# A change to a kernel

A Trainium2 kernel in raw Bass. Each change is traced through the code before it is run; then its result is given, and at the end why.

## The inputs

The reference program's inputs, by name, type and shape:

~~~text
x: float32 [384, 1024]
src: int32 [6528]
dst: int32 [6528]
edge_type_5: int32 [6528]
L0_gnn_edge_type_weights: float32 [4]
L0_gnn_wq: float32 [1024, 1024]
L0_gnn_bq: float32 [1024]
L0_gnn_wk: float32 [1024, 1024]
L0_gnn_bk: float32 [1024]
L0_gnn_wv: float32 [1024, 1024]
L0_gnn_bv: float32 [1024]
L0_gnn_wiq: float32 [1024, 1024]
L0_gnn_biq: float32 [1024]
L0_gnn_wik: float32 [1024, 1024]
L0_gnn_bik: float32 [1024]
L0_gnn_wiv: float32 [1024, 1024]
L0_gnn_biv: float32 [1024]
L0_gnn_wo: float32 [1024, 1024]
L0_gnn_bo: float32 [1024]
~~~

## The kernel

This version passes the check below. Parts that the changes do not touch are left out, as marked.

~~~python
from contextlib import ExitStack
import numpy as np
import concourse.bass as bass
from concourse import mybir
F32 = mybir.dt.float32
F32R = mybir.dt.float32r
F16 = mybir.dt.float16
BF16 = mybir.dt.bfloat16
I32 = mybir.dt.int32
ALU = mybir.AluOpType
ACT = mybir.ActivationFunctionType
P = 128
N = 384
F = 1024
H = 16
D = F // H
NT = N // P
KT = F // P
PAIRS = H // 2
E = 6528
ET = E // P
EG = 4
GROUPS = -(-ET // EG)
DST_ROW = 64
NW = 3 + 3 + 1
SLABS = NW * KT
HALF = 512
GS = F // HALF
KS = KT // GS
RAW = 3
RING = 4
AHEAD = RING - 1
HOTS = 2 * EG
EPS = 1e-5
LOW = -3.0e38
SCALE = 1.0 / float(np.sqrt(D))
EXP0 = 24
assert SCALE == 0.125 and H * D == F and ET * P == E and EXP0 + 4 * ET < 254
V0, VV0, Q0, K0, QK0, O0 = 0, KT, 2 * KT, 3 * KT, 4 * KT, 6 * KT
BQ, BK, BV, BIQ, BIK, BIV = (n * KT for n in range(6))
UNITS_FIRST = 1
UNITS_OF_SLAB = [2, 1, 2, 1, 2, 1, 2, 1]
TILES_AHEAD = 3
assert UNITS_FIRST + sum(UNITS_OF_SLAB) == GROUPS
def tiles_of(group):
    return range(group * EG, min((group + 1) * EG, ET))
def gat_kernel(nc, slabs, x, edge_cols, edge_rows, edge_weights, biases, bo, out):
    with ExitStack() as ctx:
        def sb(name, shape, dt):
            return ctx.enter_context(nc.sbuf_tensor(name, shape, dt))
        def sem(name):
            return ctx.enter_context(nc.semaphore(name))
        x_sb = sb("x_sb", [P, NT, F], F32)
        a_hi = sb("a_hi", [P, KT, N], F32R)
        a_lo = sb("a_lo", [P, KT, N], F32R)
# ... lines 56 to 64 left out
        k2_hi = sb("k2_hi", [P, 2, 2, N], F32R)
        k2_lo = sb("k2_lo", [P, 2, 2, N], F32R)
        work = sb("work", [P, NT * N + N], F32)
        prob = sb("prob", [P, 2, NT, N], F32)
# ... lines 69 to 71 left out
        bias = sb("bias", [P, 6 * KT], F32)
# ... lines 73 to 89 left out
        ew = sb("ew", [P, 4], F32)
        sp = sb("sp", [P, 5, 4], F32)
        stats = sb("stats", [P, NT, 2, 6], F32)
        mean_var = sb("mean_var", [P, NT, 2], F32)
        var_eps = sb("var_eps", [P, NT], F32)
        minus_half = sb("minus_half", [P, NT], F32)
        rstd = sb("rstd", [P, NT], F32)
        shift = sb("shift", [P, NT], F32)
# ... lines 98 to 100 left out
        row_inv = sb("row_inv", [P, 2, NT], F32)
# ... lines 102 to 108 left out
        head_out = work2[:, F:F + N]
        diag = prob[:, 0]
        pick = prob
        winner = x_sb[:, 0:2, :].rearrange("p a b -> p (a b)")[:, 0:NT * N].rearrange("p (t n) -> p t n", n=N)
        cls = x_sb[:, 1:3, :].rearrange("p a b -> p (a b)")[:, 2 * F - NT * N:].bitcast(I32).rearrange("p (t n) -> p t n", n=N)
        bank = [ctx.enter_context(nc.psum_tensor(f"bank{i}", [P, HALF], F32)) for i in range(8)]
        mask_bank = bank[0:3]
        key_bank = bank[6:8]
        h_bank = [bank[5], bank[4], bank[3]]
        tile_bank = bank[3:5]
        v2_bank = [bank[5:8], bank[0:3]]
        score_bank = bank[0:3]
        pt_bank = bank[5:8]
        pair_bank = bank[3]
        head_bank = bank[4]
        out_bank = [[bank[3], bank[0], bank[1]], [bank[2], bank[5], bank[6]]]
        edges_in, small_in, y_in = sem("edges_in"), sem("small_in"), sem("y_in")
        x_in = [sem(f"x_in{t}") for t in range(NT)]
        slab_in = [sem(f"slab_in{r}") for r in range(RAW)]
        const_step, iota_ok, select_ok, above_ok = sem("const_step"), sem("iota_ok"), sem("select_ok"), sem("above_ok")
        tile_expo_ok, ident_ok, diag_ok = sem("tile_expo_ok"), sem("ident_ok"), sem("diag_ok")
        edge_step, rows_ok, keys_done, later_ok, value_ok = (
            sem("edge_step"), sem("rows_ok"), sem("keys_done"), sem("later_ok"), sem("value_ok"))
        expo_live = sem("expo_live")
        hot_ok, hot_used = sem("hot_ok"), sem("hot_used")
        sp_step, sp_in, sp_exp, sp_ln, sp_ok = sem("sp_step"), sem("sp_in"), sem("sp_exp"), sem("sp_ln"), sem("sp_ok")
        mask_step, mask_ok = sem("mask_step"), sem("mask_ok")
        stats_step, stats_agg, var_ok, rstd_ok, shift_ok, h_ok = (
            sem("stats_step"), sem("stats_agg"), sem("var_ok"), sem("rstd_ok"), sem("shift_ok"), sem("h_ok"))
        h_turned, h_hi, h_lo = sem("h_turned"), sem("h_hi"), sem("h_lo")
        slab_hi, slab_lo, slab_used = sem("slab_hi"), sem("slab_lo"), sem("slab_used")
        tile_hi, tile_lo, k2_step = sem("tile_hi"), sem("tile_lo"), sem("k2_step")
        v2_done, v2_hi, v2_lo = sem("v2_done"), sem("v2_hi"), sem("v2_lo")
        score_done, masked, neg_max_ok = sem("score_done"), sem("masked"), sem("neg_max_ok")
        exp_done, inv_ok, prob_ok = sem("exp_done"), sem("inv_ok"), sem("prob_ok")
        pt_done, pt_hi_ok, pt_lo_ok = sem("pt_done"), sem("pt_hi_ok"), sem("pt_lo_ok")
        head_done, half_ok, head_sum, head_hi, head_lo = (
            sem("head_done"), sem("half_ok"), sem("head_sum"), sem("head_hi"), sem("head_lo"))
        y_ok, out_done, out_ok, stored = sem("y_ok"), sem("out_done"), sem("out_ok"), sem("stored")
        block = ctx.enter_context(nc.Block())
        def tile_place(t):
            stage, j = t // KT, t % KT
            if stage < 3:
                hi, lo, b = [(b_hi, b_lo, BV), (b_hi, b_lo, BQ), (c_hi, c_lo, BK)][stage]
                return hi[:, j, :], lo[:, j, :], b + j, tile_bank[t % 2]
            pair, which = (t - 3 * KT) // 2, t % 2
            return None, None, (BIQ, BIK)[which] + pair, bank[4] if t - 3 * KT in (1, 3) else pair_bank
        def tile_hi_count(t):
            return t + 1 + max(0, t + 1 - 3 * KT)
        def split_place(s):
            j = s - O0 - KS
            if j < 0:
                return w_hi[:, s % RING, :], w_lo[:, s % RING, :]
            hi, lo = (b_hi, b_lo) if j < 3 else (c_hi, c_lo)
            part = slice(j % 3 * F, (j % 3 + 1) * F)
            return tuple(a[:, :, :].rearrange("p k n -> p (k n)")[:, part] for a in (hi, lo))
        def wait_split_place(eng, s):
            if s >= O0 + KS:
                eng.wait_ge(slab_used, O0)
            elif s >= RING:
                eng.wait_ge(slab_used, s - RING + 1)
        def slab_of(t):
            return t if t < KT else t + KT
        def rows_of(h):
            own = (h % 2) * D
            return slice(own, own + D), slice(D - own, 2 * D - own)
        @block.sync
        def _(sp_eng):
            sp_eng.dma_start(rows_i[:], edge_rows).then_inc(edges_in, 16)
            sp_eng.dma_start(cols_i[:], edge_cols).then_inc(edges_in, 16)
            for t in range(NT):
                sp_eng.dma_start(x_sb[:, t, :], x[t * P:(t + 1) * P, :]).then_inc(x_in[t], 16)
            for s in range(SLABS):
                if s >= RAW:
                    sp_eng.wait_ge(slab_lo, s - RAW + 1)
                sp_eng.dma_start(raw[:, s % RAW, :], slabs[s]).then_inc(slab_in[s % RAW], 16)
                if s == 0:
                    sp_eng.dma_start(bias[:], biases).then_inc(small_in, 16)
                    sp_eng.dma_start(ew[:], edge_weights.rearrange("(a n) -> a n", a=1).to_broadcast([P, 4])).then_inc(small_in, 16)
                if s == Q0 + 2:
                    sp_eng.wait_ge(h_turned, KT)
                    sp_eng.wait_ge(mask_ok, 1)
                    for t in range(NT):
                        sp_eng.dma_start(y[:, t, :], x[t * P:(t + 1) * P, :]).then_inc(y_in, 16)
                    sp_eng.dma_start(bo_sb, bo.rearrange("(a n) -> a n", a=1).to_broadcast([P, F])).then_inc(y_in, 16)
            for g in range(GS):
                for t in range(NT):
                    sp_eng.wait_ge(out_ok, g * NT + t + 1)
                    sp_eng.dma_start(out[t * P:(t + 1) * P, g * HALF:(g + 1) * HALF],
                                     y[:, t, g * HALF:(g + 1) * HALF]).then_inc(stored, 16)
            sp_eng.wait_ge(stored, 16 * GS * NT)
        @block.gpsimd
        def _(pool):
            nc.gpsimd.iota(iota[:], pattern=[[1, N]], base=0, channel_multiplier=0,
                           allow_small_or_imprecise_dtypes=True).then_inc(iota_ok, 1)
            nc.gpsimd.memset(select[:], 0.0).then_inc(const_step, 1)
            nc.gpsimd.memset(above[:], 1.0).then_inc(const_step, 1)
            nc.gpsimd.memset(ident[:], 0.0).then_inc(const_step, 1)
            nc.gpsimd.memset(diag[:], 0.0).then_inc(const_step, 1)
            nc.gpsimd.memset(minus_half[:], -0.5).then_inc(const_step, 1)
            nc.gpsimd.iota(tile_expo[:], pattern=[[4, ET]], base=EXP0, channel_multiplier=0,
                           allow_small_or_imprecise_dtypes=True).then_inc(tile_expo_ok, 1)
            pool.wait_ge(const_step, 5)
            nc.gpsimd.affine_select(out=select[:], in_=select[:], compare_op=ALU.not_equal, fill=float(N),
                                    base=0, pattern=[[-1, ET]], channel_multiplier=1).then_inc(const_step, 1)
            pool.wait_ge(const_step, 6)
            nc.gpsimd.affine_select(out=select[:], in_=select[:], compare_op=ALU.not_equal, fill=1.0,
                                    base=-DST_ROW, pattern=[[-1, ET]], channel_multiplier=1).then_inc(select_ok, 1)
            nc.gpsimd.affine_select(out=above[:], in_=above[:], compare_op=ALU.is_gt, fill=0.0,
                                    base=0, pattern=[[1, P]], channel_multiplier=-1).then_inc(above_ok, 1)
            nc.gpsimd.affine_select(out=ident[:], in_=ident[:], compare_op=ALU.not_equal, fill=1.0,
                                    base=0, pattern=[[-1, P]], channel_multiplier=1).then_inc(ident_ok, 1)
            for t in range(NT):
                nc.gpsimd.affine_select(out=diag[:, t, :], in_=diag[:, t, :], compare_op=ALU.not_equal,
                                        fill=2.0 ** (EXP0 - 1 - 127), base=t * P, pattern=[[-1, N]],
                                        channel_multiplier=1).then_inc(diag_ok, 1)
            for t in range(NT):
                pool.wait_ge(var_ok, t + 1)
                nc.gpsimd.tensor_tensor(rstd[:, t:t + 1], var_eps[:, t:t + 1], minus_half[:, 0:1],
                                        ALU.pow).then_inc(rstd_ok, 1)
            def split_lo(s):
                pool.wait_ge(slab_hi, s + 1)
                hi, lo = split_place(s)
                nc.gpsimd.tensor_tensor(lo, raw[:, s % RAW, :], hi.bitcast(F32), ALU.subtract).then_inc(slab_lo, 1)
            def pair_lo_part(pair):
                pool.wait_ge(head_hi, pair + 1)
                nc.gpsimd.tensor_tensor(a_lo[:, pair, :], head_out, a_hi[:, pair, :].bitcast(F32),
                                        ALU.subtract).then_inc(head_lo, 1)
            for s in range(QK0 + TILES_AHEAD + AHEAD):
                split_lo(s)
                if s == Q0 + 2 * AHEAD:
                    pool.wait_ge(y_in, 16 * (NT + 1))
                    for t in range(NT):
                        nc.gpsimd.tensor_tensor(y[:, t, :], y[:, t, :], bo_sb, ALU.add).then_inc(y_ok, 1)
            for i in range(H + 1):
                if i >= 3 and i % 2 == 1:
                    pair_lo_part((i - 3) // 2)
                if i < H:
                    for t in range(NT):
                        pool.wait_ge(inv_ok, i * NT + t + 1)
                        nc.gpsimd.tensor_scalar(prob[:, i % 2, t, :], prob[:, i % 2, t, :],
                                                row_inv[:, i % 2, t:t + 1], 1.0, ALU.mult,
                                                ALU.mult).then_inc(prob_ok, 1)
                split_lo(QK0 + TILES_AHEAD + AHEAD + i)
            pair_lo_part(PAIRS - 1)
            split_lo(SLABS - 1)
        @block.scalar
        def _(act):
            def split_hi(s):
                act.wait_ge(slab_in[s % RAW], 16 * (s // RAW + 1))
                wait_split_place(act, s)
                nc.scalar.activation(split_place(s)[0], raw[:, s % RAW, :], ACT.Copy).then_inc(slab_hi, 1)
            def tile_hi_part(t):
                hi, _, b, psum = tile_place(t)
                act.wait_ge(slab_used, slab_of(t) + 1)
                if t < 3 * KT:
                    nc.scalar.activation(hi, psum[:, 0:N], ACT.Identity, bias=bias[:, b:b + 1]).then_inc(tile_hi, 1)
                    return
                turn, dst = (t - 3 * KT) // 2 % 2, (q2, k2_hi)[t % 2]
                for h in range(2):
                    own, _ = rows_of(h)
                    nc.scalar.activation(dst[own, turn, h, :], psum[own, 0:N], ACT.Identity,
                                         bias=bias[own, b:b + 1]).then_inc(tile_hi, 1)
            for t in range(NT):
                if t == NT - 1:
                    split_hi(0)
                act.wait_ge(shift_ok, t + 1)
                nc.scalar.activation(x_sb[:, t, :], x_sb[:, t, :], ACT.Relu, scale=rstd[:, t:t + 1],
                                     bias=shift[:, t:t + 1]).then_inc(h_ok, 1)
            for k in range(KT):
                act.wait_ge(h_turned, k + 1)
                nc.scalar.activation(a_hi[:, k, :], h_bank[k % 3][:, 0:N], ACT.Copy).then_inc(h_hi, 1)
            for s in range(1, AHEAD):
                split_hi(s)
            act.wait_ge(small_in, 32)
            for s in range(QK0 + TILES_AHEAD):
                split_hi(s + AHEAD)
                if s < VV0:
                    tile_hi_part(s)
                    if s == 2:
                        act.wait_ge(sp_in, 1)
                        nc.scalar.activation(sp[:, 2, :], sp[:, 1, :], ACT.Exp).then_inc(sp_exp, 1)
                        act.wait_ge(sp_exp, 1)
                        nc.scalar.activation(sp[:, 3, :], sp[:, 2, :], ACT.Ln, bias=1.0).then_inc(sp_ln, 1)
                elif s < Q0:
                    g, k = (s - VV0) // KS, (s - VV0) % KS
                    if k == KS - 1:
                        for t in range(NT):
                            if t < NT - 1:
                                act.wait_ge(v2_done, g * (NT - 1) + t + 1)
                            else:
                                act.wait_ge(slab_used, s + 1)
                            pairs = PAIRS // GS
                            nc.scalar.activation(
# ... lines 303 to 305 left out
                else:
                    tile_hi_part(s - KT)
            def pair_hi_part(pair):
                act.wait_ge(head_sum, 2 * pair + 2)
                nc.scalar.activation(a_hi[:, pair, :], head_out, ACT.Copy).then_inc(head_hi, 1)
            for i in range(H + 1):
                if i >= 3 and i % 2 == 1:
                    pair_hi_part((i - 3) // 2)
                if i >= 1:
                    for m in range(NT):
                        act.wait_ge(pt_done, (i - 1) * NT + m + 1)
                        nc.scalar.activation(pt_hi[:, m, :], pt_bank[m][:, 0:N], ACT.Copy).then_inc(pt_hi_ok, 1)
                if i < H:
                    act.wait_ge(neg_max_ok, i + 1)
                    for t in range(NT):
                        nc.scalar.activation(prob[:, i % 2, t, :], prob[:, i % 2, t, :], ACT.Exp, scale=SCALE,
# ... lines 322 to 326 left out
                if i >= 1:
                    own, other = rows_of(i - 1)
                    act.wait_ge(head_done, i)
                    b = BIV + (i - 1) // 2
                    nc.scalar.activation(half_sum[own, :], head_bank[other, 0:N], ACT.Identity,
                                         bias=bias[own, b:b + 1]).then_inc(half_ok, 1)
            pair_hi_part(PAIRS - 1)
            split_hi(SLABS - 1)
        @block.vector
        def _(dve):
            dve.wait_ge(edges_in, 32)
            nc.vector.tensor_copy(rows[:], rows_i[:]).then_inc(rows_ok, 1)
            nc.vector.tensor_copy(cols[:], cols_i[:, 0:2, :]).then_inc(edge_step, 1)
            nc.vector.tensor_scalar(type3[:], cols_i[:, 2, :], 3, None, ALU.add).then_inc(edge_step, 1)
            dve.wait_ge(edge_step, 2)
            nc.vector.scalar_tensor_tensor(key[:], cols[:, 0, :], float(N), cols[:, 1, :],
                                           op0=ALU.mult, op1=ALU.add).then_inc(edge_step, 1)
            nc.vector.tensor_scalar(cls_e[:], type3[:], 3, None, ALU.bitwise_and).then_inc(edge_step, 1)
            dve.wait_ge(tile_expo_ok, 1)
            dve.wait_ge(edge_step, 4)
            nc.vector.tensor_tensor(expo[:], cls_e[:], tile_expo[:], ALU.add).then_inc(edge_step, 1)
            def shift_part(t):
                dve.wait_ge(rstd_ok, t + 1)
                nc.vector.scalar_tensor_tensor(shift[:, t:t + 1], mean_var[:, t, 0:1], -1.0, rstd[:, t:t + 1],
                                               op0=ALU.mult, op1=ALU.mult).then_inc(shift_ok, 1)
            for t in range(NT):
                dve.wait_ge(x_in[t], 16)
                for b in range(2):
                    nc.vector.bn_stats(stats[:, t, b, :], x_sb[:, t, b * HALF:(b + 1) * HALF]).then_inc(stats_step, 1)
                dve.wait_ge(stats_step, 2 * (t + 1))
                nc.vector.bn_aggr(mean_var[:, t, :], stats[:, t, :, :]).then_inc(stats_agg, 1)
                dve.wait_ge(stats_agg, t + 1)
                nc.vector.tensor_scalar(var_eps[:, t:t + 1], mean_var[:, t, 1:2], EPS, None, ALU.add).then_inc(var_ok, 1)
                if t >= 1:
                    shift_part(t - 1)
            shift_part(NT - 1)
            def softplus_in():
                dve.wait_ge(small_in, 32)
                nc.vector.tensor_scalar(sp[:, 0, :], ew[:], -1.0, None, ALU.mult).then_inc(sp_step, 1)
                nc.vector.tensor_scalar(sp[:, 4, :], ew[:], 0.0, None, ALU.max).then_inc(sp_step, 1)
                dve.wait_ge(sp_step, 1)
                nc.vector.tensor_tensor(sp[:, 1, :], sp[:, 0, :], ew[:], ALU.min).then_inc(sp_in, 1)
            def softplus_out():
                dve.wait_ge(sp_ln, 1)
                dve.wait_ge(sp_step, 2)
                nc.vector.tensor_tensor(sp[:, 0, :], sp[:, 3, :], sp[:, 4, :], ALU.add).then_inc(sp_step, 1)
                dve.wait_ge(sp_step, 3)
                nc.vector.tensor_scalar(sp[:, 1, :], sp[:, 0, :], 1.0 / SCALE, None, ALU.mult).then_inc(sp_ok, 1)
            def edge_unit(g):
                tiles = tiles_of(g)
                dve.wait_ge(keys_done, g + 1)
                dve.wait_ge(above_ok, 1)
                for t in tiles:
                    if t >= 2:
                        dve.wait_ge(later_ok, t - 1)
                    nc.vector.scalar_tensor_tensor(
                        junk[:, t % 2, :], key_bank[g % 2][:, (t % EG) * P:(t % EG + 1) * P], key[:, t:t + 1], above[:],
                        op0=ALU.is_equal, op1=ALU.mult, accum_out=later[:, t:t + 1]).then_inc(later_ok, 1)
                a, b = tiles[0], tiles[-1] + 1
                dve.wait_ge(later_ok, b)
                nc.vector.scalar_tensor_tensor(live_expo[:, a:b], later[:, a:b], 0.0, expo[:, a:b],
                                               op0=ALU.is_equal, op1=ALU.mult).then_inc(expo_live, 1)
                dve.wait_ge(expo_live, g + 1)
                nc.vector.tensor_scalar(value_bits[:, a:b], live_expo[:, a:b], float(1 << 23), None,
                                        ALU.mult).then_inc(value_ok, 1)
                dve.wait_ge(iota_ok, 1)
                for t in tiles:
                    if t >= HOTS:
                        dve.wait_ge(hot_used, t - HOTS + 1)
                    nc.vector.tensor_scalar(hot_src[:, t % HOTS, :], iota[:], cols[:, 0, t:t + 1], None,
                                            ALU.is_equal).then_inc(hot_ok, 1)
                    if t == a:
                        dve.wait_ge(value_ok, g + 1)
                    nc.vector.tensor_scalar(hot_dst[:, t % HOTS, :], iota[:], cols[:, 1, t:t + 1],
                                            value_bits[:, t:t + 1].bitcast(F32), ALU.is_equal,
                                            ALU.mult).then_inc(hot_ok, 1)
            def tile_lo_part(t):
                hi, lo, b, psum = tile_place(t)
                if t < 3 * KT:
                    dve.wait_ge(tile_hi, t + 1)
                    nc.vector.scalar_tensor_tensor(lo, psum[:, 0:N], bias[:, b:b + 1], hi.bitcast(F32),
                                                   op0=ALU.add, op1=ALU.subtract).then_inc(tile_lo, 1)
                    return
                pair, is_k = (t - 3 * KT) // 2, t % 2
                turn = pair % 2
                for h in range(2):
                    own, other = rows_of(h)
                    dve.wait_ge(tile_hi, tile_hi_count(t) - 1 + h)
                    hi = (q2, k2_hi)[is_k][own, turn, h, :].bitcast(F32)
                    lo = k2_lo[own, turn, h, :] if is_k else q2[other, turn, h, :]
                    last = nc.vector.scalar_tensor_tensor(lo, psum[own, 0:N], bias[own, b:b + 1], hi, op0=ALU.add,
                                                          op1=ALU.subtract)
                    if is_k:
                        last.then_inc(k2_step, 1)
                        nc.vector.tensor_copy(k2_hi[other, turn, h, :], hi)
                if is_k:
                    for h in range(2):
                        own, other = rows_of(h)
                        dve.wait_ge(k2_step, 2 * pair + h + 1)
                        last = nc.vector.tensor_copy(k2_lo[other, turn, h, :], k2_lo[own, turn, h, :].bitcast(F32))
                last.then_inc(tile_lo, 1)
            def build_mask():
                dve.wait_ge(hot_used, ET)
                dve.wait_ge(diag_ok, NT)
                for t in range(NT):
                    nc.vector.tensor_tensor(winner[:, t, :], mask_bank[t][:, 0:N], diag[:, t, :],
                                            ALU.max).then_inc(mask_step, 1)
                dve.wait_ge(mask_step, NT)
                nc.vector.tensor_scalar(cls[:], winner[:].bitcast(I32), 23, 3, ALU.logical_shift_right,
                                        ALU.bitwise_and).then_inc(mask_step, 1)
                nc.vector.tensor_scalar(mask[:], winner[:], 0.0, LOW, ALU.is_equal, ALU.mult).then_inc(mask_step, 1)
                dve.wait_ge(sp_ok, 1)
                for c in range(4):
                    dve.wait_ge(mask_step, NT + 2 + 2 * c)
                    nc.vector.tensor_scalar(pick[:, c % 2], cls[:], float(c), sp[:, 1, c:c + 1], ALU.is_equal,
                                            ALU.mult).then_inc(mask_step, 1)
                    dve.wait_ge(mask_step, NT + 3 + 2 * c)
                    nc.vector.tensor_tensor(mask[:], mask[:], pick[:, c % 2], ALU.add).then_inc(
                        mask_step if c < 3 else mask_ok, 1)
            for g in range(UNITS_FIRST):
                edge_unit(g)
            for k in range(KT):
                dve.wait_ge(h_hi, k + 1)
                nc.vector.tensor_tensor(a_lo[:, k, :], h_bank[k % 3][:, 0:N], a_hi[:, k, :].bitcast(F32),
                                        ALU.subtract).then_inc(h_lo, 1)
            unit = UNITS_FIRST
            for s in range(QK0 + TILES_AHEAD):
                if s < VV0:
                    for _ in range(UNITS_OF_SLAB[s]):
                        edge_unit(unit)
                        unit += 1
                    tile_lo_part(s)
# ... lines 459 to 464 left out
                elif s < Q0:
                    g, k = (s - VV0) // KS, (s - VV0) % KS
                    if k == KS - 1:
                        for t in range(NT):
                            dve.wait_ge(v2_hi, g * NT + t + 1)
                            pairs = slice(g * PAIRS // GS, (g + 1) * PAIRS // GS)
                            nc.vector.tensor_tensor(
                                v2[:, t, pairs, 1:3, :], v2_bank[g][t][:, :].rearrange("p (a b d) -> p a b d", b=2, d=D),
                                v2[:, t, pairs, 0:4:3, :].bitcast(F32), ALU.subtract).then_inc(v2_lo, 1)
                else:
                    tile_lo_part(s - KT)
            for i in range(H + 1):
                if i < H:
# ... lines 478 to 486 left out
                    nc.vector.tensor_scalar(neg_max[:, i % 2, :], row_max[:, i % 2, :], -SCALE, None,
                                            ALU.mult).then_inc(neg_max_ok, 1)
                if i >= 1:
                    for m in range(NT):
                        dve.wait_ge(pt_hi_ok, (i - 1) * NT + m + 1)
                        nc.vector.tensor_tensor(pt_lo[:, m, :], pt_bank[m][:, 0:N], pt_hi[:, m, :].bitcast(F32),
                                                ALU.subtract).then_inc(pt_lo_ok, 1)
                if i < H:
                    for t in range(NT):
                        dve.wait_ge(exp_done, i * NT + t + 1)
                        nc.vector.reciprocal(row_inv[:, i % 2, t:t + 1], row_sum[:, i % 2, t:t + 1]).then_inc(inv_ok, 1)
                if i < H - TILES_AHEAD:
                    tile_lo_part(3 * KT + TILES_AHEAD + i)
                if i >= 1:
                    own, _ = rows_of(i - 1)
                    dve.wait_ge(half_ok, i)
                    if i >= 3:
                        dve.wait_ge(head_lo, (i - 1) // 2)
                    nc.vector.tensor_tensor(head_out[own, :], head_bank[own, 0:N], half_sum[own, :],
                                            ALU.add).then_inc(head_sum, 1)
            dve.wait_ge(y_ok, NT)
            for g in range(GS):
                for t in range(NT):
                    dve.wait_ge(out_done, g * NT + t + 1)
                    part = slice(g * HALF, (g + 1) * HALF)
                    nc.vector.tensor_tensor(y[:, t, part], out_bank[g][t][:, :], y[:, t, part],
                                            ALU.add).then_inc(out_ok, 1)
        @block.tensor
        def _(pe):
            def products(psum, w, a, first, last):
                nc.tensor.matmul(psum, w[0], a[0], start=first, stop=False)
                nc.tensor.matmul(psum, w[0], a[1], start=False, stop=False)
                return nc.tensor.matmul(psum, w[1], a[0], start=False, stop=last)
            def keys(g):
                for t in tiles_of(g):
                    mm = nc.tensor.matmul(key_bank[g % 2][:, (t % EG) * P:(t % EG + 1) * P],
                                          select[:, t:t + 1].to_broadcast([P, P]), rows[:], start=True, stop=True)
                mm.then_inc(keys_done, 1)
            def edge_unit(g):
                for t in tiles_of(g):
                    pe.wait_ge(hot_ok, 2 * (t + 1))
                    for n in range(NT):
                        mm = nc.tensor.matmul(mask_bank[n][:, 0:N], hot_src[:, t % HOTS, n * P:(n + 1) * P],
                                              hot_dst[:, t % HOTS, :], start=(t == 0), stop=(t == ET - 1))
                    mm.then_inc(hot_used, 1)
                if g + 2 < GROUPS:
                    pe.wait_ge(later_ok, tiles_of(g)[-1] + 1)
                    keys(g + 2)
            def split_slab(s):
                pe.wait_ge(slab_lo, s + 1)
                return split_place(s)
            def tile(t, a_h, a_l):
                hi, lo = split_slab(slab_of(t))
                if t >= 3 * KT + 4:
                    pe.wait_ge(tile_lo, t)
                elif t >= 2:
                    pe.wait_ge(tile_lo, t - 1)
                psum = tile_place(t)[3]
                for k in range(KT):
                    if t == 0:
                        pe.wait_ge(h_lo, max(k + 1, KT - 2))
                    c = slice(k * P, (k + 1) * P)
                    mm = products(psum[:, 0:N], (hi[:, c], lo[:, c]), (a_h[:, k, :], a_l[:, k, :]), k == 0, k == KT - 1)
                mm.then_inc(slab_used, 1)
            def moving(s, base, a_h, a_l, banks, done):
                hi, lo = split_slab(s)
                g, part = (s - base) // KS, (s - base) % KS
                for n in range(NT):
                    m = slice(n * P, (n + 1) * P)
                    for b in range(GS):
                        k, c = part * GS + b, slice(b * HALF, (b + 1) * HALF)
                        mm = products(banks[g][n][:, :], (a_h[:, k, m], a_l[:, k, m]), (hi[:, c], lo[:, c]),
                                      k == 0, k == KT - 1)
                    if n == NT - 1:
                        mm.then_inc(slab_used, 1)
                    elif part == KS - 1:
                        mm.then_inc(done, 1)
            pe.wait_ge(rows_ok, 1)
            pe.wait_ge(select_ok, 1)
            keys(0)
            keys(1)
            pe.wait_ge(h_ok, NT)
            pe.wait_ge(ident_ok, 1)
            for k in range(KT):
                if k == 3:
                    for g in range(UNITS_FIRST):
                        edge_unit(g)
                if k >= 3:
                    pe.wait_ge(h_lo, k - 2)
                for t in range(NT):
                    mm = nc.tensor.transpose(h_bank[k % 3][:, t * P:(t + 1) * P], x_sb[:, t, k * P:(k + 1) * P], ident[:])
                mm.then_inc(h_turned, 1)
            unit = UNITS_FIRST
            for t in range(KT):
                tile(t, a_hi, a_lo)
                for _ in range(UNITS_OF_SLAB[t]):
                    edge_unit(unit)
                    unit += 1
            for s in range(VV0, Q0):
                if s == VV0 + KS:
                    pe.wait_ge(mask_step, NT)
                if s - VV0 < KS:
                    pe.wait_ge(tile_lo, (s - VV0 + 1) * GS)
                moving(s, VV0, b_hi, b_lo, v2_bank, v2_done)
            for t in range(KT, 3 * KT):
                tile(t, a_hi, a_lo)
            def pair_tile(t):
                if t % 2 == 0:
                    tile(t, b_hi, b_lo)
                else:
                    tile(t, c_hi, c_lo)
            def scores(h):
                turn = h // 2 % 2
                if h % 2 == 0:
                    pe.wait_ge(tile_lo, 3 * KT + h + 2)
                for n in range(NT):
                    if h >= 1:
                        pe.wait_ge(masked, (h - 1) * NT + n + 1)
                    m = slice(n * P, (n + 1) * P)
                    nc.tensor.matmul(score_bank[n][:, 0:N], q2[:, turn, h % 2, m], k2_hi[:, turn, h % 2, :],
                                     start=True, stop=False)
                    nc.tensor.matmul(score_bank[n][:, 0:N], q2[:, turn, h % 2, m], k2_lo[:, turn, h % 2, :],
                                     start=False, stop=True).then_inc(score_done, 1)
            def turn_probs(h):
                pe.wait_ge(prob_ok, (h + 1) * NT)
                for m in range(NT):
                    if h >= 1:
                        pe.wait_ge(pt_lo_ok, (h - 1) * NT + m + 1)
                    for n in range(NT):
                        mm = nc.tensor.transpose(pt_bank[m][:, n * P:(n + 1) * P],
                                                 prob[:, h % 2, n, m * P:(m + 1) * P], ident[:])
                    mm.then_inc(pt_done, 1)
            def heads_values(h):
                pair = h // 2
                if h >= 1:
                    pe.wait_ge(head_sum, h)
                else:
                    pe.wait_ge(tile_lo, 3 * KT + 4)
                for m in range(NT):
                    pe.wait_ge(pt_lo_ok, h * NT + m + 1)
                    w = v2[:, m, pair, 2 * (h % 2):2 * (h % 2) + 2, :]
                    nc.tensor.matmul(head_bank[:, 0:N], w, pt_hi[:, m, :], start=(m == 0), stop=False)
                    mm = nc.tensor.matmul(head_bank[:, 0:N], w, pt_lo[:, m, :], start=False, stop=(m == NT - 1))
                mm.then_inc(head_done, 1)
            def out_part(g, n, ks):
                m = slice(n * P, (n + 1) * P)
                for k in ks:
                    s, b = O0 + g * KS + k // GS, k % GS
                    pe.wait_ge(head_lo, k + 1)
                    hi, lo = split_slab(s)
                    c = slice(b * HALF, (b + 1) * HALF)
                    mm = products(out_bank[g][n][:, :], (a_hi[:, k, m], a_lo[:, k, m]), (hi[:, c], lo[:, c]),
                                  k == 0, k == KT - 1)
                if k == KT - 1:
                    mm.then_inc(out_done, 1)
# ... lines 642 to 672 left out
def kernel(x, src, dst, edge_type_5, L0_gnn_edge_type_weights, L0_gnn_wq, L0_gnn_bq, L0_gnn_wk, L0_gnn_bk,
# ... lines 674 to 677 left out
    def stay(w):
        return np.asarray(w).reshape(KT, P, KT, P).transpose(0, 3, 2, 1).reshape(KT, P, F)
    def move(w):
        return np.asarray(w).reshape(GS, HALF, KS, GS, P).transpose(0, 2, 4, 3, 1).reshape(KT, P, F)
# ... lines 682 to 696 left out
    args = [nc.dram_tensor(name, a.shape, mybir.dt.from_np(a.dtype), kind="ExternalInput").ap()
            for name, a in arrays.items()]
    out = nc.dram_tensor("out_y", (N, F), F32, kind="ExternalOutput").ap()
# ... lines 700 to 702 left out
~~~

## The check

Each version is built for the chip and then run in the instruction-level simulator with its race detector on. The run must end, and the outputs must be finite and agree with the reference within bounds. A version can fail by a data race, a semaphore race, a deadlock, NaN or inf, wrong values, a read of memory that it has not written, or a refusal by the build. The simulator fills memory that was never written with NaN and refuses most reads of bytes that still belong to an earlier tile.

## Change 1, to the kernel above

~~~diff
--- before.py
+++ after.py
@@ -38,10 +38,10 @@
 assert SCALE == 0.125 and H * D == F and ET * P == E and EXP0 + 4 * ET < 254
 V0, VV0, Q0, K0, QK0, O0 = 0, KT, 2 * KT, 3 * KT, 4 * KT, 6 * KT
 BQ, BK, BV, BIQ, BIK, BIV = (n * KT for n in range(6))
-UNITS_FIRST = 1
-UNITS_OF_SLAB = [2, 1, 2, 1, 2, 1, 2, 1]
+UNITS_OF_SLAB = [0, 2, 1, 2, 2, 1, 2, 2]
+PAIRS_BY_POOL = PAIRS - 2
 TILES_AHEAD = 3
-assert UNITS_FIRST + sum(UNITS_OF_SLAB) == GROUPS
+assert 1 + sum(UNITS_OF_SLAB) == GROUPS
 def tiles_of(group):
     return range(group * EG, min((group + 1) * EG, ET))
 def gat_kernel(nc, slabs, x, edge_cols, edge_rows, edge_weights, biases, bo, out):
@@ -114,7 +114,7 @@
         bank = [ctx.enter_context(nc.psum_tensor(f"bank{i}", [P, HALF], F32)) for i in range(8)]
         mask_bank = bank[0:3]
         key_bank = bank[6:8]
-        h_bank = [bank[5], bank[4], bank[3]]
+        h_bank = [bank[5], bank[4], bank[7]]
         tile_bank = bank[3:5]
         v2_bank = [bank[5:8], bank[0:3]]
         score_bank = bank[0:3]
@@ -138,6 +138,7 @@
         h_turned, h_hi, h_lo = sem("h_turned"), sem("h_hi"), sem("h_lo")
         slab_hi, slab_lo, slab_used = sem("slab_hi"), sem("slab_lo"), sem("slab_used")
         tile_hi, tile_lo, k2_step = sem("tile_hi"), sem("tile_lo"), sem("k2_step")
+        k2_read = sem("k2_read")
         v2_done, v2_hi, v2_lo = sem("v2_done"), sem("v2_hi"), sem("v2_lo")
         score_done, masked, neg_max_ok = sem("score_done"), sem("masked"), sem("neg_max_ok")
         exp_done, inv_ok, prob_ok = sem("exp_done"), sem("inv_ok"), sem("prob_ok")
@@ -176,7 +177,10 @@
         def _(sp_eng):
             sp_eng.dma_start(rows_i[:], edge_rows).then_inc(edges_in, 16)
             sp_eng.dma_start(cols_i[:], edge_cols).then_inc(edges_in, 16)
-            for t in range(NT):
+            for b in range(2):
+                half = slice(b * HALF, (b + 1) * HALF)
+                sp_eng.dma_start(x_sb[:, 0, half], x[0:P, half]).then_inc(x_in[0], 16)
+            for t in range(1, NT):
                 sp_eng.dma_start(x_sb[:, t, :], x[t * P:(t + 1) * P, :]).then_inc(x_in[t], 16)
             for s in range(SLABS):
                 if s >= RAW:
@@ -241,16 +245,15 @@
                     for t in range(NT):
                         nc.gpsimd.tensor_tensor(y[:, t, :], y[:, t, :], bo_sb, ALU.add).then_inc(y_ok, 1)
             for i in range(H + 1):
-                if i >= 3 and i % 2 == 1:
+                if i >= 3 and i % 2 == 1 and (i - 3) // 2 < PAIRS_BY_POOL:
                     pair_lo_part((i - 3) // 2)
-                if i < H:
+                if i < H - TILES_AHEAD:
                     for t in range(NT):
                         pool.wait_ge(inv_ok, i * NT + t + 1)
                         nc.gpsimd.tensor_scalar(prob[:, i % 2, t, :], prob[:, i % 2, t, :],
                                                 row_inv[:, i % 2, t:t + 1], 1.0, ALU.mult,
                                                 ALU.mult).then_inc(prob_ok, 1)
                 split_lo(QK0 + TILES_AHEAD + AHEAD + i)
-            pair_lo_part(PAIRS - 1)
             split_lo(SLABS - 1)
         @block.scalar
         def _(act):
@@ -273,8 +276,9 @@
                 if t == NT - 1:
                     split_hi(0)
                 act.wait_ge(shift_ok, t + 1)
-                nc.scalar.activation(x_sb[:, t, :], x_sb[:, t, :], ACT.Relu, scale=rstd[:, t:t + 1],
-                                     bias=shift[:, t:t + 1]).then_inc(h_ok, 1)
+                for part in (slice(0, F),) if t < NT - 1 else (slice(0, HALF), slice(HALF, F)):
+                    nc.scalar.activation(x_sb[:, t, part], x_sb[:, t, part], ACT.Relu, scale=rstd[:, t:t + 1],
+                                         bias=shift[:, t:t + 1]).then_inc(h_ok, 1)
             for k in range(KT):
                 act.wait_ge(h_turned, k + 1)
                 nc.scalar.activation(a_hi[:, k, :], h_bank[k % 3][:, 0:N], ACT.Copy).then_inc(h_hi, 1)
@@ -290,6 +294,8 @@
                         nc.scalar.activation(sp[:, 2, :], sp[:, 1, :], ACT.Exp).then_inc(sp_exp, 1)
                         act.wait_ge(sp_exp, 1)
                         nc.scalar.activation(sp[:, 3, :], sp[:, 2, :], ACT.Ln, bias=1.0).then_inc(sp_ln, 1)
+                        act.wait_ge(sp_ln, 1)
+                        nc.scalar.activation(sp[:, 2, :], sp[:, 1, :], ACT.Exp).then_inc(sp_exp, 1)
                 elif s < Q0:
                     g, k = (s - VV0) // KS, (s - VV0) % KS
                     if k == KS - 1:
@@ -349,31 +355,7 @@
                 dve.wait_ge(rstd_ok, t + 1)
                 nc.vector.scalar_tensor_tensor(shift[:, t:t + 1], mean_var[:, t, 0:1], -1.0, rstd[:, t:t + 1],
                                                op0=ALU.mult, op1=ALU.mult).then_inc(shift_ok, 1)
-            for t in range(NT):
-                dve.wait_ge(x_in[t], 16)
-                for b in range(2):
-                    nc.vector.bn_stats(stats[:, t, b, :], x_sb[:, t, b * HALF:(b + 1) * HALF]).then_inc(stats_step, 1)
-                dve.wait_ge(stats_step, 2 * (t + 1))
-                nc.vector.bn_aggr(mean_var[:, t, :], stats[:, t, :, :]).then_inc(stats_agg, 1)
-                dve.wait_ge(stats_agg, t + 1)
-                nc.vector.tensor_scalar(var_eps[:, t:t + 1], mean_var[:, t, 1:2], EPS, None, ALU.add).then_inc(var_ok, 1)
-                if t >= 1:
-                    shift_part(t - 1)
-            shift_part(NT - 1)
-            def softplus_in():
-                dve.wait_ge(small_in, 32)
-                nc.vector.tensor_scalar(sp[:, 0, :], ew[:], -1.0, None, ALU.mult).then_inc(sp_step, 1)
-                nc.vector.tensor_scalar(sp[:, 4, :], ew[:], 0.0, None, ALU.max).then_inc(sp_step, 1)
-                dve.wait_ge(sp_step, 1)
-                nc.vector.tensor_tensor(sp[:, 1, :], sp[:, 0, :], ew[:], ALU.min).then_inc(sp_in, 1)
-            def softplus_out():
-                dve.wait_ge(sp_ln, 1)
-                dve.wait_ge(sp_step, 2)
-                nc.vector.tensor_tensor(sp[:, 0, :], sp[:, 3, :], sp[:, 4, :], ALU.add).then_inc(sp_step, 1)
-                dve.wait_ge(sp_step, 3)
-                nc.vector.tensor_scalar(sp[:, 1, :], sp[:, 0, :], 1.0 / SCALE, None, ALU.mult).then_inc(sp_ok, 1)
-            def edge_unit(g):
-                tiles = tiles_of(g)
+            def edge_unit_later(g, tiles):
                 dve.wait_ge(keys_done, g + 1)
                 dve.wait_ge(above_ok, 1)
                 for t in tiles:
@@ -382,6 +364,8 @@
                     nc.vector.scalar_tensor_tensor(
                         junk[:, t % 2, :], key_bank[g % 2][:, (t % EG) * P:(t % EG + 1) * P], key[:, t:t + 1], above[:],
                         op0=ALU.is_equal, op1=ALU.mult, accum_out=later[:, t:t + 1]).then_inc(later_ok, 1)
+            def edge_unit_hot(g):
+                tiles = tiles_of(g)
                 a, b = tiles[0], tiles[-1] + 1
                 dve.wait_ge(later_ok, b)
                 nc.vector.scalar_tensor_tensor(live_expo[:, a:b], later[:, a:b], 0.0, expo[:, a:b],
@@ -400,6 +384,36 @@
                     nc.vector.tensor_scalar(hot_dst[:, t % HOTS, :], iota[:], cols[:, 1, t:t + 1],
                                             value_bits[:, t:t + 1].bitcast(F32), ALU.is_equal,
                                             ALU.mult).then_inc(hot_ok, 1)
+            def edge_unit(g):
+                edge_unit_later(g, tiles_of(g))
+                edge_unit_hot(g)
+            for t in range(NT):
+                for b in range(2):
+                    if t == 0 or b == 0:
+                        dve.wait_ge(x_in[t], 16 * (b + 1))
+                    nc.vector.bn_stats(stats[:, t, b, :], x_sb[:, t, b * HALF:(b + 1) * HALF]).then_inc(stats_step, 1)
+                    if t >= 1 and b == 0:
+                        shift_part(t - 1)
+                dve.wait_ge(stats_step, 2 * (t + 1))
+                nc.vector.bn_aggr(mean_var[:, t, :], stats[:, t, :, :]).then_inc(stats_agg, 1)
+                dve.wait_ge(stats_agg, t + 1)
+                nc.vector.tensor_scalar(var_eps[:, t:t + 1], mean_var[:, t, 1:2], EPS, None, ALU.add).then_inc(var_ok, 1)
+                if t == 0:
+                    edge_unit_later(0, range(0, 1))
+            edge_unit_later(0, range(1, EG))
+            shift_part(NT - 1)
+            def softplus_in():
+                dve.wait_ge(small_in, 32)
+                nc.vector.tensor_scalar(sp[:, 0, :], ew[:], -1.0, None, ALU.mult).then_inc(sp_step, 1)
+                nc.vector.tensor_scalar(sp[:, 4, :], ew[:], 0.0, None, ALU.max).then_inc(sp_step, 1)
+                dve.wait_ge(sp_step, 1)
+                nc.vector.tensor_tensor(sp[:, 1, :], sp[:, 0, :], ew[:], ALU.min).then_inc(sp_in, 1)
+            def softplus_out():
+                dve.wait_ge(sp_ln, 1)
+                dve.wait_ge(sp_step, 2)
+                nc.vector.tensor_tensor(sp[:, 0, :], sp[:, 3, :], sp[:, 4, :], ALU.add).then_inc(sp_step, 1)
+                dve.wait_ge(sp_step, 3)
+                nc.vector.tensor_scalar(sp[:, 1, :], sp[:, 0, :], 1.0 / SCALE, None, ALU.mult).then_inc(sp_ok, 1)
             def tile_lo_part(t):
                 hi, lo, b, psum = tile_place(t)
                 if t < 3 * KT:
@@ -414,17 +428,28 @@
                     dve.wait_ge(tile_hi, tile_hi_count(t) - 1 + h)
                     hi = (q2, k2_hi)[is_k][own, turn, h, :].bitcast(F32)
                     lo = k2_lo[own, turn, h, :] if is_k else q2[other, turn, h, :]
-                    last = nc.vector.scalar_tensor_tensor(lo, psum[own, 0:N], bias[own, b:b + 1], hi, op0=ALU.add,
-                                                          op1=ALU.subtract)
+                    mm = nc.vector.scalar_tensor_tensor(lo, psum[own, 0:N], bias[own, b:b + 1], hi, op0=ALU.add,
+                                                        op1=ALU.subtract)
                     if is_k:
-                        last.then_inc(k2_step, 1)
-                        nc.vector.tensor_copy(k2_hi[other, turn, h, :], hi)
-                if is_k:
+                        mm.then_inc(k2_step if h == 0 else k2_read, 1)
+                if not is_k:
+                    mm.then_inc(tile_lo, 1)
+                else:
                     for h in range(2):
                         own, other = rows_of(h)
-                        dve.wait_ge(k2_step, 2 * pair + h + 1)
+                        nc.vector.tensor_copy(k2_hi[other, turn, h, :], k2_hi[own, turn, h, :].bitcast(F32))
+                    for h in range(2):
+                        own, other = rows_of(h)
+                        if h == 0:
+                            dve.wait_ge(k2_step, pair + 1)
+                        else:
+                            dve.wait_ge(k2_read, pair + 1)
                         last = nc.vector.tensor_copy(k2_lo[other, turn, h, :], k2_lo[own, turn, h, :].bitcast(F32))
-                last.then_inc(tile_lo, 1)
+                    last.then_inc(tile_lo, 1)
+            def pair_lo_part(pair):
+                dve.wait_ge(head_hi, pair + 1)
+                nc.vector.tensor_tensor(a_lo[:, pair, :], head_out, a_hi[:, pair, :].bitcast(F32),
+                                        ALU.subtract).then_inc(head_lo, 1)
             def build_mask():
                 dve.wait_ge(hot_used, ET)
                 dve.wait_ge(diag_ok, NT)
@@ -443,13 +468,12 @@
                     dve.wait_ge(mask_step, NT + 3 + 2 * c)
                     nc.vector.tensor_tensor(mask[:], mask[:], pick[:, c % 2], ALU.add).then_inc(
                         mask_step if c < 3 else mask_ok, 1)
-            for g in range(UNITS_FIRST):
-                edge_unit(g)
+            edge_unit_hot(0)
             for k in range(KT):
                 dve.wait_ge(h_hi, k + 1)
                 nc.vector.tensor_tensor(a_lo[:, k, :], h_bank[k % 3][:, 0:N], a_hi[:, k, :].bitcast(F32),
                                         ALU.subtract).then_inc(h_lo, 1)
-            unit = UNITS_FIRST
+            unit = 1
             for s in range(QK0 + TILES_AHEAD):
                 if s < VV0:
                     for _ in range(UNITS_OF_SLAB[s]):
@@ -495,8 +519,15 @@
                     for t in range(NT):
                         dve.wait_ge(exp_done, i * NT + t + 1)
                         nc.vector.reciprocal(row_inv[:, i % 2, t:t + 1], row_sum[:, i % 2, t:t + 1]).then_inc(inv_ok, 1)
+                if H - TILES_AHEAD <= i < H:
+                    for t in range(NT):
+                        dve.wait_ge(inv_ok, i * NT + t + 1)
+                        nc.vector.tensor_scalar(prob[:, i % 2, t, :], prob[:, i % 2, t, :],
+                                                row_inv[:, i % 2, t:t + 1], None, ALU.mult).then_inc(prob_ok, 1)
                 if i < H - TILES_AHEAD:
                     tile_lo_part(3 * KT + TILES_AHEAD + i)
+                if i == H - 1:
+                    pair_lo_part(PAIRS - 2)
                 if i >= 1:
                     own, _ = rows_of(i - 1)
                     dve.wait_ge(half_ok, i)
@@ -504,6 +535,7 @@
                         dve.wait_ge(head_lo, (i - 1) // 2)
                     nc.vector.tensor_tensor(head_out[own, :], head_bank[own, 0:N], half_sum[own, :],
                                             ALU.add).then_inc(head_sum, 1)
+            pair_lo_part(PAIRS - 1)
             dve.wait_ge(y_ok, NT)
             for g in range(GS):
                 for t in range(NT):
@@ -535,19 +567,23 @@
             def split_slab(s):
                 pe.wait_ge(slab_lo, s + 1)
                 return split_place(s)
-            def tile(t, a_h, a_l):
+            def tile(t, a_h, a_l, ks=range(KT)):
                 hi, lo = split_slab(slab_of(t))
                 if t >= 3 * KT + 4:
-                    pe.wait_ge(tile_lo, t)
+                    if t % 2 == 0:
+                        pe.wait_ge(k2_read, t // 2 - 3 * KT // 2)
+                    else:
+                        pe.wait_ge(tile_lo, t)
                 elif t >= 2:
                     pe.wait_ge(tile_lo, t - 1)
                 psum = tile_place(t)[3]
-                for k in range(KT):
+                for k in ks:
                     if t == 0:
-                        pe.wait_ge(h_lo, max(k + 1, KT - 2))
+                        pe.wait_ge(h_lo, k + 1)
                     c = slice(k * P, (k + 1) * P)
                     mm = products(psum[:, 0:N], (hi[:, c], lo[:, c]), (a_h[:, k, :], a_l[:, k, :]), k == 0, k == KT - 1)
-                mm.then_inc(slab_used, 1)
+                if k == KT - 1:
+                    mm.then_inc(slab_used, 1)
             def moving(s, base, a_h, a_l, banks, done):
                 hi, lo = split_slab(s)
                 g, part = (s - base) // KS, (s - base) % KS
@@ -564,21 +600,25 @@
             pe.wait_ge(rows_ok, 1)
             pe.wait_ge(select_ok, 1)
             keys(0)
-            keys(1)
             pe.wait_ge(h_ok, NT)
             pe.wait_ge(ident_ok, 1)
             for k in range(KT):
-                if k == 3:
-                    for g in range(UNITS_FIRST):
-                        edge_unit(g)
+                if k == HALF // P:
+                    pe.wait_ge(h_ok, NT + 1)
                 if k >= 3:
                     pe.wait_ge(h_lo, k - 2)
                 for t in range(NT):
                     mm = nc.tensor.transpose(h_bank[k % 3][:, t * P:(t + 1) * P], x_sb[:, t, k * P:(k + 1) * P], ident[:])
                 mm.then_inc(h_turned, 1)
-            unit = UNITS_FIRST
+                if k >= 2:
+                    tile(0, a_hi, a_lo, [k - 2])
+            tile(0, a_hi, a_lo, range(KT - 2, KT))
+            keys(1)
+            edge_unit(0)
+            unit = 1
             for t in range(KT):
-                tile(t, a_hi, a_lo)
+                if t >= 1:
+                    tile(t, a_hi, a_lo)
                 for _ in range(UNITS_OF_SLAB[t]):
                     edge_unit(unit)
                     unit += 1
~~~

### Trace

1. The diff, hunk by hunk.
- Constants: `UNITS_FIRST` goes, `UNITS_OF_SLAB` becomes `[0, 2, 1, 2, 2, 1, 2, 2]`, `PAIRS_BY_POOL = 6` is new.
- `h_bank[2]` moves from bank 3 to bank 7, which is also `key_bank[1]`. Semaphore `k2_read` is new.
- Sync: the load of `x_sb[:, 0]` becomes two DMAs, both on `x_in[0]`.
- Pool: normalises heads 0..12 only, does pairs 0..5 only.
- Scalar: the last Relu is in two halves; a second `Exp` of `sp[:, 1]` into `sp[:, 2]`.
- Vector: `edge_unit` split in two, statistics loop reordered, `tile_lo_part` reordered, `pair_lo_part` and three heads' normalisation added.
- Tensor: `tile` takes `ks` and is interleaved with the transposes; `keys(1)` and `edge_unit(0)` come later; even pair tiles wait on `k2_read`.

2. Unit count. The sum is 12, plus 1 is 13, and `GROUPS` = ceil(51/4) = 13. No remaining printed use of `UNITS_FIRST` is left.

3. The x load. Two DMAs are queued back to back with no wait between them: `x[0:P, 0:512]` and `x[0:P, 512:1024]`, each `.then_inc(x_in[0], 16)`. Vector at t=0, b=0 runs `dve.wait_ge(x_in[t], 16 * (b + 1))`, a wait for 16, then `bn_stats` on columns 0..511. At b=1 the wait is for 32. For t=1 and 2 the wait is 16 with one DMA on the semaphore. Can the wait for 16 be met by something other than the first DMA? The Trainium skill's page on DMA says that a DMA raises its semaphore once per participating engine, that completion is not FIFO per issuing queue, and that two DMAs in flight on one semaphore can let a wait for the first one's count pass early. Here 15 increments from the first and one from the second give 16 while some partitions of the first half are still landing. Nothing else orders that `bn_stats` behind the first DMA. The other printed DMA waits do not have this shape: `edges_in` is waited at 32, the total of two; `small_in` at 32; `y_in` at 64; `stored` at 96, the total of six; and a `slab_in[r]` slot gets its next DMA only after `slab_lo`. This one stays open as a fault.

4. Statistics. `shift_part(t-1)` now follows `bn_stats` b=0 of tile t; it needs `rstd_ok` t, which pool gives after `var_ok` t. `stats_step` is awaited at 2, 4, 6. Relu of tile t follows `shift_ok` t+1, after both `bn_stats` of that tile. `edge_unit_later(0, range(0, 1))` needs `keys_done` 1, given by `keys(0)` before PE waits on `h_ok`; its `key` operand lies behind `edge_step` 4 only by queue order for the producer, and `edge_step` 4 includes it. No cycle.

5. Relu halves. `h_ok` reaches 3 after the first half of tile 2, 4 after the second. Transposes k=0..3 read columns 0..511; at k = `HALF // P` = 4 PE waits for 4. Closed.

6. Interleaved tile 0.
- k=2: PE transposes into bank 7, then `tile(0, ..., [0])` waits `slab_lo` 1 and `h_lo` 1. Scalar does `split_hi(0)` before its last Relu, and pool reaches `split_lo(0)` after `rstd`, so slab 0 is ready independently of PE's transposes.
- k=5: waits `h_lo` 3, transposes into bank 7, tile 0 k=3 waits `h_lo` 4.
- End: k=6, 7 wait `h_lo` 7 and 8; `slab_used` rises only at k=7.
Tile 0 accumulates in bank 3 while transposes use 5, 4, 7, so no start flag clears it. Tile 1 writes bank 4 after `h_lo` 8, hence after all readers. `keys(1)` writes bank 7 likewise after `h_lo` 8.

7. Edge units. PE: unit 0 after tile 0, units 1, 2 after tile 1, unit 3 after tile 2. Vector at s=1: unit 2 needs `keys_done` 3 (PE unit 0) and `hot_used` 4 at t=11. At s=3: unit 5 needs unit 3 used, after PE tile 2, whose wait is `tile_lo` 1. Last, s=7: unit 12 needs `hot_used` through unit 10, after tile 6, which waits `tile_lo` 5. No cycle.

8. Softplus. The new Exp reads `sp[:, 1, :]` after `sp_ln` 1, and `softplus_out` writes `sp[:, 1]` after `sp_ln` 1 and its own `sp_step` waits. Is the read before the write? If `softplus_out` is called after `tile_lo_part(3)` or later, `tile_hi` 4 comes from Scalar behind the Exp on a strict FIFO and orders it. The call site is in left-out lines 459 to 464, so this cannot be decided. The `sp[:, 2]` overwrite is behind Ln by `act.wait_ge(sp_ln, 1)`.

9. Pair tiles. t=28 waits `k2_read` 28//2-12 = 2: pair 1's second read of its PSUM is complete, and tile 26's reads of bank 3 precede it. t=30 waits 3, covering tile 29 in bank 3. Scalar's reads precede through `tile_hi`. Odd t=29 waits `tile_lo` 29. In `tile_lo_part`, the `k2_hi` copies come after both `tile_hi` waits, and the `k2_lo` copies wait on `k2_step` and `k2_read` at pair+1. Sound.

10. Two producers on one semaphore. `prob_ok`: pool gives 39 through head 12. Vector's first is in i=13, after its `pt_hi_ok` wait for head 12, itself behind PE's `prob_ok` 39. `head_lo`: pool gives 6; Vector's pair 6 at i=15 follows its own i=14 wait for `head_lo` 6. `head_hi` 7 depends on `head_sum` 14, given at i=14, and pair 7 on `head_sum` 16. Both handovers are ordered. `head_out` is overwritten at i=15 after `head_lo` 7. The new Vector `tensor_scalar` takes a [P, 1] fp32 scalar in SBUF and waits on `inv_ok`, legal.

11. Weighing. Banks, units and handovers close. Step 3 does not: the wait for 16 on `x_in[0]` can be met by increments of either DMA. It stands at the first statistics instruction, before anything from step 8, and is a structural property of the semaphore, whatever the values come out as. The data hazard on half 0 is its consequence. The forecast is a semaphore race, with doubt over whether the detector treats one queue's DMAs as ordered.

Verdict before the run: it fails with a semaphore race (chance of passing: 32 in 100).

### Result

The version failed with a semaphore race.

~~~text
SemaphoreRace: DVE (I-955) waits for semaphore $103 x_in0 >= 16, which can be met by SP (I-54) (incremented it to 16) and also by SP (I-55) (incremented it to 32): on hardware the wait may pass after either.
~~~

## Trying a fix

Step 3 found this fault. SP's I-54 and I-55 are the two half loads of `x_sb[:, 0]`, both on `x_in0`; DVE's I-955 waits for 16, which increments from both can make up. Each half needs its own semaphore. The other printed DMA waits lack this shape.

~~~diff
--- before.py
+++ after.py
@@ -124,5 +124,5 @@
         out_bank = [[bank[3], bank[0], bank[1]], [bank[2], bank[5], bank[6]]]
         edges_in, small_in, y_in = sem("edges_in"), sem("small_in"), sem("y_in")
-        x_in = [sem(f"x_in{t}") for t in range(NT)]
+        x_in = [sem(f"x_in{t}") for t in range(NT + 1)]
         slab_in = [sem(f"slab_in{r}") for r in range(RAW)]
         const_step, iota_ok, select_ok, above_ok = sem("const_step"), sem("iota_ok"), sem("select_ok"), sem("above_ok")
@@ -180,5 +180,5 @@
             for b in range(2):
                 half = slice(b * HALF, (b + 1) * HALF)
-                sp_eng.dma_start(x_sb[:, 0, half], x[0:P, half]).then_inc(x_in[0], 16)
+                sp_eng.dma_start(x_sb[:, 0, half], x[0:P, half]).then_inc(x_in[b * NT], 16)
             for t in range(1, NT):
                 sp_eng.dma_start(x_sb[:, t, :], x[t * P:(t + 1) * P, :]).then_inc(x_in[t], 16)
@@ -391,5 +391,5 @@
                 for b in range(2):
                     if t == 0 or b == 0:
-                        dve.wait_ge(x_in[t], 16 * (b + 1))
+                        dve.wait_ge(x_in[t if b == 0 else NT], 16)
                     nc.vector.bn_stats(stats[:, t, b, :], x_sb[:, t, b * HALF:(b + 1) * HALF]).then_inc(stats_step, 1)
                     if t >= 1 and b == 0:
~~~

Each of the four semaphores in `x_in` now counts one DMA to 16, so no wait can be met by another load, and the split and early statistics stay. One more semaphore fits within the 256 on the core, of which some are reserved. The doubt is a hidden second fault: the repeated `Exp` reads `sp[:, 1, :]` without a direct order against `softplus_out`, whose call is left out but likely lies late enough. The moved bank and handovers traced sound, so a pass is more likely. Chance of passing: 77 in 100.

The patched version passed the check.

The run confirms the forecast; it was a simulator run, and the patched version was not run on a chip. The patch cures the fault: each half has a semaphore with one source. It keeps both the split load and the early first `bn_stats`, adds no wait, and costs one semaphore. The forecast guessed from left-out lines that `softplus_out` is called late enough. The pass agrees with that but does not show the call site.

## Why change 1 failed

The rule that decides the case comes from the Trainium skill's page on DMA: a DMA's 16 increments arrive engine by engine, so early ones of a second DMA can fill the first one's count. The wait for 32 was sound, since it needs every increment of both.

Before the change, one DMA per tile fed `x_in[t]`, so 16 meant that the whole tile had landed.

On a chip the values can come out wrong: `bn_stats` could read stale columns 0..511 in some partitions. The skill reports such stale partitions on trn2 from another program. This kernel on a chip: not run.

The trace in hindsight. Step 3 decided it and holds. The result settles the doubt in step 11, whether the detector treats one queue's DMAs as ordered: it does not for this wait. Step 8 rested on left-out lines, the call site of `softplus_out`, and left the second read of `sp[:, 1, :]` undecided. The patch does not touch those lines, and the patched version passed the simulator, which settles nothing about a chip.

To carry over. When DMAs that can be in flight together, such as the parts of a split load, are waited for separately, check that each has its own semaphore: an intermediate multiple of 16 on a shared one does not show that the first of them landed. Sharing is safe where the later DMA's increments are ordered after the wait, or after the increments that the wait counts.
